# A change to a kernel

A Trainium2 kernel in raw Bass. Each change is traced through the code before it is run; then its result is given, and at the end why.

## The inputs

From the reference program:

~~~python
kernel_name = 'mk_lm_tower_d1_tok_ids1024_r4_e8c4a8'
~~~

The reference program's inputs, by name, type and shape:

~~~text
x: int32 [1, 2048]
L0_tok_weight: float32 [32000, 256]
L0_attn_w_cq: float32 [256, 96]
L0_attn_g_qnorm: float32 [96]
L0_attn_w_dq_nope: float32 [96, 512]
L0_attn_w_dq_rope: float32 [96, 1024]
L0_attn_w_ckv: float32 [256, 32]
L0_attn_g_kvnorm: float32 [32]
L0_attn_w_dk_nope: float32 [32, 512]
L0_attn_w_dv: float32 [32, 512]
L0_attn_w_krope: float32 [256, 64]
L0_attn_w_imp: float32 [256, 1]
L0_attn_w_selk: float32 [256, 1536]
L0_attn_w_selv: float32 [256, 512]
L0_attn_w_wink: float32 [256, 1536]
L0_attn_w_winv: float32 [256, 512]
L0_attn_w_gate: float32 [256, 3]
L0_attn_w_proj: float32 [512, 256]
L0_ffn_router_w: float32 [8, 256]
L0_ffn_w_gate: float32 [8, 512, 256]
L0_ffn_w_up: float32 [8, 512, 256]
L0_ffn_w_down: float32 [8, 256, 512]
~~~

## The kernel

This version passes the check below. Parts that the changes do not touch are left out, as marked.

~~~python
from contextlib import ExitStack
import concourse.bass as bass
from concourse import mybir
F32 = mybir.dt.float32
F32R = mybir.dt.float32r
BF16 = mybir.dt.bfloat16
I32 = mybir.dt.int32
ALU = mybir.AluOpType
ACT = mybir.ActivationFunctionType
AX = mybir.AxisListType
P = 128
T = 2048
C = 256
NT = T // P
KC = C // P
H = 16
NOPE, ROPE, HALF = 32, 64, 32
DQK = NOPE + ROPE
DV = 32
QL, KVL = 96, 32
KEEP = 64
VOCAB = 32000
SCALE = float(DQK) ** -0.5
MASKED = -1.0e30
CH = 512
NJ = T // CH
WINDOW, SELECT, LATENT = 0, 1, 2
NB = 3
GATE = {LATENT: 0, SELECT: 1, WINDOW: 2}
# ... lines 30 to 34 left out
class Count:
    def __init__(self, eng, sem, base=0, after=None):
        self.eng, self.sem, self.base, self.n, self.after = eng, sem, base, 0, after
    def add(self, ins):
        self.n += 1
        return ins.then_inc(self.sem, 1)
    def wait(self):
        self.eng.wait_ge(self.sem, self.base + self.n)
        if self.after is not None:
            self.eng.sem_inc(self.after, 1)
class Signal:
    def __init__(self, sem, per, t0=0, k0=0, prime=None):
        self.sem, self.per, self.t0, self.k0 = sem, per, t0, k0
        self.prime_by = per if prime is None else prime
    def prime(self, eng):
        eng.sem_inc(self.sem, self.prime_by)
    def wait(self, eng, t, k):
        eng.wait_ge(self.sem, self.per * t + (self.prime_by - self.per * self.t0 + k - self.k0 + 1))
    def after(self, ins):
        return ins.then_inc(self.sem, 1)
def embed(nc, g, x, weight):
    ROWS = VOCAB // P
    NCHUNK, BUF = 16, 4
# ... lines 58 to 60 left out
    with ExitStack() as ctx:
# ... lines 62 to 64 left out
        part = tile("abs_part", [P, 2 * NCHUNK])
        tot = tile("abs_tot", [P, 1])
        scale = tile("scale", [P, 4])
        idx = tile("tok_idx", [P, NT], I32)
        rows = tile("tok_rows", [P, NT, C])
# ... lines 70 to 116 left out
        def _(act):
            for n in range(NCHUNK):
# ... lines 119 to 121 left out
                nc.scalar.activation(junk[:], wbuf[:, n % BUF, 0:SPLIT], ACT.Abs,
                                     accum_out=part[:, n:n + 1]).then_inc(s["act"], 1)
            act.wait_ge(s["tern"], 1)
            nc.scalar.activation(h0[:].rearrange("p t c -> p (t c)"), rows[:].rearrange("p t c -> p (t c)"),
                                 ACT.Copy, scale=g.inv[:, 0:1]).then_inc(s["h0"], 1)
# ... lines 127 to 134 left out
        def _(pe):
            pe.wait_ge(s["const"], 1)
            pe.wait_ge(s["scale"], 1)
            nc.tensor.matmul(pt[:, 0:1], g.ones[:], tot[:], start=True, stop=True).then_inc(s["pe"], 1)
        @block.vector
        def _(dve):
# ... lines 141 to 147 left out
            nc.vector.tensor_reduce(tot[:], part[:], axis=AX.X, op=ALU.add).then_inc(s["scale"], 1)
# ... lines 149 to 159 left out
            nc.vector.tensor_tensor(rows[:], rows[:], below[:], ALU.subtract).then_inc(s["tern"], 1)
# ... lines 161 to 178 left out
def project(nc, g, a):
    with ExitStack() as ctx:
# ... lines 181 to 192 left out
        t1 = tile("kr_t1", [DQK, CH])
        t2 = tile("kr_t2", [DQK, CH])
        full = tile("kr_full", [DQK, CH])
        bank = [ctx.enter_context(nc.psum_tensor(f"b_ps{i}", [P, CH], F32)) for i in range(8)]
# ... lines 197 to 201 left out
        def _(sp):
            for lo, w in ((CQ0, a["w_cq"]), (CKV0, a["w_ckv"]), (KR0, a["w_krope"]), (IMP0, a["w_imp"]), (GATE0, a["w_gate"])):
                sp.dma_start(wsm[:, :, lo:lo + w.shape[1]], w.rearrange("(k p) n -> p k n", p=P)).then_inc(s["w"], 16)
            sp.dma_start(wv[:], a["w_winv"].rearrange("(k p) n -> p k n", p=P)).then_inc(s["wd"], 16)
            sp.dma_start(wd[QL:P, :], a["w_dv"]).then_inc(s["wd"], 16)
            sp.dma_start(g.row_dram[0:1, :].rearrange("o (t p) -> p (o t)", p=P), g.rstd[:]).then_inc(s["arst"], 16)
            sp.wait_ge(s["arst"], 16)
            sp.dma_start(g.cos_a[:], g.row_dram[0:1, :].to_broadcast([DQK, T])).then_inc(s["arld"], 16)
# ... lines 210 to 219 left out
        def _(pool):
# ... lines 221 to 223 left out
            pool.dma_start(gains[:, 0:QL], a["g_qnorm"].rearrange("(o n) -> o n", o=1).to_broadcast([P, QL])).then_inc(s["gain"], 16)
            pool.dma_start(gains[:, QL:P], a["g_kvnorm"].rearrange("(o n) -> o n", o=1).to_broadcast([P, KVL])).then_inc(s["gain"], 16)
# ... lines 226 to 246 left out
        def _(pe):
# ... lines 248 to 292 left out
            pe.wait_ge(s["llo"], NJ)
# ... lines 294 to 302 left out
        def _(act):
            act.wait_ge(s["w"], 80)
            nc.scalar.copy(wsm_hi[:], wsm[:]).then_inc(s["whi"], 1)
            for n in range(0, 8, 2):
# ... lines 307 to 310 left out
                nc.scalar.copy(g.uT[:, kc, j * CH:(j + 1) * CH], bank[n % 4][:]).then_inc(s["ut"], 1)
            for t in range(NT):
                act.wait_ge(s["sm"], t + 1)
                nc.scalar.activation(g.sm[:, t, :], bank[4 + t % 2][:, 0:NS], ACT.Copy, scale=g.rstd[:, t:t + 1]).then_inc(s["smev"], 1)
            act.wait_ge(s["wd"], 32)
            nc.scalar.copy(wv_hi[:], wv[:]).then_inc(s["whi"], 1)
            nc.scalar.copy(wd_hi[QL:P, :], wd[QL:P, :]).then_inc(s["whi"], 1)
            for t in range(NT):
                act.wait_ge(s["vps"], t + 1)
                nc.scalar.activation(vt[:, :, t, :], bank[t % 4][:].rearrange("p (h d) -> p h d", h=H), ACT.Copy,
                                     scale=g.rstd[:, t:t + 1]).then_inc(s["vev"], 1)
            act.wait_ge(s["std"], 1)
            nc.scalar.activation(ss[:], ss[:], ACT.Sqrt).then_inc(s["rt"], 1)
            for j in range(NJ):
                act.wait_ge(s["full"], j + 1)
                nc.scalar.copy(g.k1_hi[0:DQK, j * CH:(j + 1) * CH], full[:]).then_inc(s["khi"], 1)
            for j in range(NJ):
                act.wait_ge(s["lt"], j + 1)
                nc.scalar.copy(g.lat_hi[:, j * CH:(j + 1) * CH], bank[j % 2][:]).then_inc(s["lhi"], 1)
            act.wait_ge(s["vst"], 16)
            for t in range(NT):
                act.wait_ge(s["v1ps"], t + 1)
                nc.scalar.copy(vt[:, :, t, :], bank[t % 4][:].rearrange("p (h d) -> p h d", h=H)).then_inc(s["v1ev"], 1)
        @block.vector
        def _(dve):
# ... lines 336 to 345 left out
            nc.vector.tensor_tensor(wd_lo[QL:P, :], wd[QL:P, :], wd_hi[QL:P, :].bitcast(F32), ALU.subtract).then_inc(s["wlo"], 1)
# ... lines 347 to 350 left out
            nc.vector.tensor_scalar(krot[:, :, NOPE:NOPE + HALF], g.sm[:, :, KR0 + HALF:KR0 + ROPE], -1.0, None, ALU.mult).then_inc(s["rot"], 1)
            nc.vector.tensor_copy(krot[:, :, NOPE + HALF:DQK], g.sm[:, :, KR0:KR0 + HALF]).then_inc(s["rot"], 1)
# ... lines 353 to 371 left out
            for j in range(NJ):
                c = slice(j * CH, (j + 1) * CH)
                dve.wait_ge(s["kt"], 2 * j + 1)
                nc.vector.tensor_tensor(t1[:], bank[4][0:DQK, :], g.cos[:, c], ALU.mult).then_inc(s["kt1"], 1)
                dve.wait_ge(s["kt"], 2 * j + 2)
                nc.vector.tensor_tensor(t2[:], bank[5][0:DQK, :], g.sin[:, c], ALU.mult).then_inc(s["kt1"], 1)
# ... lines 378 to 380 left out
                nc.vector.tensor_tensor(full[:], t1[:], t2[:], ALU.add).then_inc(s["full"], 1)
                dve.wait_ge(s["khi"], j + 1)
                dve.wait_ge(s["full"], j + 1)
                nc.vector.tensor_tensor(g.k1_lo[:, c], full[:], g.k1_hi[0:DQK, c].bitcast(F32), ALU.subtract).then_inc(s["klo"], 1)
# ... lines 385 to 389 left out
def select(nc, g, a):
    with ExitStack() as ctx:
# ... lines 392 to 394 left out
        before = tile("before", [P, T], BF16)
# ... lines 396 to 415 left out
        bank = [ctx.enter_context(nc.psum_tensor(f"s_ps{i}", [P, CH], F32)) for i in range(8)]
# ... lines 417 to 420 left out
        def _(sp):
            sp.dma_start(srow[:], g.row_dram[1:2, :].to_broadcast([P, T])).then_inc(s["row"], 16)
# ... lines 423 to 482 left out
        def _(act):
            act.wait_ge(s["ge"], 1)
            nc.scalar.activation(gm[:, 2:5], g.gates[:], ACT.Exp, bias=gm[:, 0:1], accum_out=gm[:, 1:2]).then_inc(s["gx"], 1)
            act.wait_ge(s["ks"], 4)
            nc.scalar.copy(g.vs[:], bank[6][0:KEEP, :].rearrange("p (h d) -> p h d", h=H)).then_inc(s["vsc"], 1)
            act.wait_ge(s["kt"], 1)
            act.wait_ge(s["c1"], 2)
            for n in range(2):
                nc.scalar.copy(khi[0:DQK, 8 * n:8 * n + 8, 0:KEEP], bank[n][0:DQK, :].rearrange("p (h k) -> p h k", h=8)).then_inc(s["khi"], 1)
            act.wait_ge(s["vsc"], 1)
        @block.vector
        def _(dve):
# ... lines 495 to 545 left out
            nc.vector.tensor_tensor(krt[:, :, NOPE + HALF:DQK], kt3[:], kt4[:], ALU.add).then_inc(s["rope"], 1)
# ... lines 547 to 551 left out
def units():
    out = []
    for b in (WINDOW, LATENT):
        out += [(b, j, k) for j in range(NJ) for k in range(4 * j + 4)]
    return out + [(SELECT, j, 0) for j in range(NJ)]
UNITS = units()
NU = len(UNITS)
HU = NU // 2 - 2
def side_tasks():
    proj = lambda what: [(what, j, rot) for j in range(NJ) for rot in (0, 1)]
    mx = lambda b: [("max", b, q, c) for q in range(NT) for c in range(q // 4 + 1)]
    at = {}
# ... lines 564 to 573 stand in the diff
ALL_SIDE = [t for i in sorted(SIDE) for t in SIDE[i]]
OWN = [t for t in ALL_SIDE if t[0] == "k1" or t in (("v", LATENT), ("v", SELECT), ("neg", 0)) or t[:2] == ("max", LATENT)]
PJ = {t: n for n, t in enumerate(t for t in ALL_SIDE if t[0] not in ("max", "v"))}
MX = {t: n for n, t in enumerate(t for t in ALL_SIDE if t[0] == "max")}
PJ_OWN = sum(t in OWN for t in PJ)
MX_OWN = sum(t in OWN for t in MX)
# ... lines 580 to 587 stand in the diff
        q_hi = [tile(f"q_hi{i}", [QA, T], F32R) for i in range(2)]
        q_lo = [tile(f"q_lo{i}", [DQK, T], F32R) for i in range(2)]
        kw_hi, kw_lo = tile("kw_hi", [QA, T], F32R), tile("kw_lo", [DQK, T], F32R)
        ks_hi = [tile(f"ks_hi{i}", [QA, P], F32R) for i in range(2)]
# ... lines 592 to 612 stand in the diff
        ps_m = [ctx.enter_context(nc.psum_tensor(f"ps_m{i}", [P, CH], F32)) for i in range(2)]
        ps_p = ctx.enter_context(nc.psum_tensor("ps_p", [P, CH], F32))
        sem = lambda n: ctx.enter_context(nc.semaphore("h_" + n))
        scores = Signal(sem("scores"), NU)
        p_full = Signal(sem("p_full"), NU)
        p_up = Signal(sem("p_up"), NU)
        lo_pool = Signal(sem("lo_pool"), len(LO_POOL))
# ... lines 620 to 627 stand in the diff
        pj = Signal(sem("pj"), len(PJ), -1, PJ_OWN, PJ_OWN)
        pj_read = Signal(sem("pj_read"), len(PJ), -1, PJ_OWN, PJ_OWN)
        mx = Signal(sem("mx"), len(MX), -1, MX_OWN, MX_OWN)
        mx_read = Signal(sem("mx_read"), len(MX), -1, MX_OWN, MX_OWN)
        roped = Signal(sem("roped"), 8, -1)
        r_full = Signal(sem("r_full"), 8, -1)
        r_up = Signal(sem("r_up"), 8, -1)
        r_lo = Signal(sem("r_lo"), 8, -1)
        nmax = Signal(sem("nmax"), 2, -1, 1)
        nmax_t = Signal(sem("nmax_t"), 2, -1, 1)
        built = Signal(sem("built"), 1, -1)
        s = {k: sem(k) for k in ("rows_w", "rows_l", "raw", "v_w", "v_l", "ks", "store", "wb", "wz", "mz", "kwz", "ones", "passed", "pe_passed", "dve_passed", "sp_passed")}
        block = ctx.enter_context(nc.Block())
        k_hi = {LATENT: [g.k1_hi] * 2, WINDOW: [kw_hi] * 2, SELECT: ks_hi}
# ... lines 642 to 652 stand in the diff
            b, j, k = UNITS[i]
            return (max(0, k - 4 * j) * P if b != SELECT else 0), (KEEP if b == SELECT else P)
        def lower_done(eng, h, i):
            i, back = (i, 0) if i >= 0 else (i + NU, 1)
            if i in LO_DVE:
                lo_dve.wait(eng, h, LO_DVE.index(i) - back * len(LO_DVE))
            else:
                lo_pool.wait(eng, h, LO_POOL.index(i) - back * len(LO_POOL))
        def load_raw(sp, h):
            sp.dma_start(raw_q[:, 0:NOPE], a["w_dq_nope"][:, bass.ds(h * NOPE, NOPE)]).then_inc(s["raw"], 16)
            sp.dma_start(raw_q[:, NOPE:DQK], a["w_dq_rope"][:, bass.ds(h * ROPE, ROPE)]).then_inc(s["raw"], 16)
# ... lines 664 to 670 stand in the diff
            sp.dma_start(ks_lo[par][:].bitcast(F32), g.ks_dram[bass.ds(h, 1), QA:QA + DQK, :].rearrange("o r k -> (o r) k")).then_inc(s["ks"], 16)
        def store_rows(sp, t, n, par):
            nmax_t.wait(sp, t, n)
            sp.sem_inc(s["sp_passed"], 1)
            for r, b in enumerate((LATENT,) if n == 0 else (WINDOW, SELECT)):
                sp.dma_start(q_hi[par][DQK + b:DQK + b + 1, :].bitcast(F32).rearrange("o (t q) -> o t q", q=P),
                             nm_t[r * NT:(r + 1) * NT, :].bitcast(F32)).then_inc(s["rows_l" if n == 0 else "rows_w"], 16)
# ... lines 678 to 712 stand in the diff
            w = Count(pool, s["wb"], NWB * (t + 1), after=s["passed"])
            pool.wait_ge(s["raw"], 64 * (t + 2))
            if not isinstance(t, int) or t >= 0:
                pj.wait(pool, t, PJ[("k1", NJ - 1)])
            pool.sem_inc(s["passed"], 1)
            w.add(nc.gpsimd.tensor_copy(wq[0][:, 0, :], raw_q[:]))
            w.add(nc.gpsimd.tensor_copy(wkw[0][:, :, 0, :], raw_kw[:]))
            w.wait()
            w.add(nc.gpsimd.tensor_copy(wk1[0][QL:P, 0:NOPE], raw_k1[QL:P, :]))
            w.wait()
            w.add(nc.gpsimd.tensor_tensor(wq[1][:, 0, :], raw_q[:], wq[0][:, 0, :].bitcast(F32), ALU.subtract))
# ... lines 724 to 736 left out
            pool.sem_inc(built.sem, 1)
# ... lines 738 to 741 left out
        def rope_sum(pool, task, t, par):
            n = rope_number(task)
            if n is not None:
                roped.wait(pool, t, n)
                r_lo.wait(pool, t, n - 2)
                r_full.after(nc.gpsimd.tensor_tensor(full[:, n % 2, :], t1[:, n % 2, :], t2[:, n % 2, :], ALU.add))
        def rope_rest(pool, task, t, par):
            n = rope_number(task)
            if n is not None:
                hi, lo = dst(task[0], par)
                c = slice(task[1] * CH, (task[1] + 1) * CH)
                r_up.wait(pool, t, n)
                r_lo.after(nc.gpsimd.tensor_tensor(lo[0:DQK, c], full[:, n % 2, :], hi[0:DQK, c].bitcast(F32), ALU.subtract))
        def lower(eng, h, i, own):
            c, rows = width(i)
# ... lines 757 to 770 stand in the diff
            nc.gpsimd.memset(mpart[:], -3.0e38).then_inc(s["mz"], 1)
            for b in ORDER:
                nc.gpsimd.memset(vals[b][:, :, 2 * DV:P].bitcast(F32), 1.0).then_inc(s["ones"], 1)
# ... lines 774 to 776 left out
            for t in wk1:
                nc.gpsimd.memset(t[QL:P, :].bitcast(F32), 0.0).then_inc(s["wz"], 1)
            nc.gpsimd.tensor_copy(kw_hi[DQK:QA, :], g.onehot[DQK:QA, WINDOW:WINDOW + 1].to_broadcast([NB, T])).then_inc(s["kwz"], 1)
# ... lines 780 to 783 left out
            for n, t in enumerate(tasks):
                rope_sum(pool, t, -1, 0)
# ... lines 786 to 794 stand in the diff
                        lower(pool, h, i, lo_pool)
# ... lines 796 to 812 stand in the diff
            if n is not None:
                r_full.wait(act, t, n)
# ... lines 815 to 836 stand in the diff
                mid()
            nc.tensor.matmul(out, hi[0:rows] if rows else hi, xlo, start=False, stop=False)
            return nc.tensor.matmul(out, lo, xhi[0:rows] if rows else xhi, start=False, stop=True)
# ... lines 840 to 842 left out
        def pe_task(pe, task, t, par):
            if task[0] == "v":
                return
            if task[0] == "max":
                _, b, q, c = task
                n = MX[task]
                if task == FIRST_MX[b]:
                    if b == LATENT:
                        k1.wait(pe, t, 3)
                    else:
                        r_up.wait(pe, t, 7 if b == WINDOW else 3)
                    if b == SELECT:
                        pe.wait_ge(s["ks"], 32 * (t + 2))
                mx_read.wait(pe, t, n - 2)
# ... lines 857 to 871 left out
            if task == ("q", 0, 0):
                built.wait(pe, t, 0)
            pj_read.wait(pe, t, n - 1)
# ... lines 875 to 887 left out
            else:
                nmax.wait(pe, t, task[1])
                pe.sem_inc(s["pe_passed"], 1)
                rows = NT * (1 + task[1])
                last = nc.tensor.transpose(ps_p[0:rows, 0:P], nm[:, 0:rows], g.ident[:])
            pj.after(last)
        def pe_scores(pe, h, par, i):
            b, j, k = UNITS[i]
            if i == 0:
                r_lo.wait(pe, h - 1, 7)
                pe.wait_ge(s["rows_w"], 32 * (h + 1))
            if i == HU:
                k1.wait(pe, h, 3)
                pe.wait_ge(s["rows_l"], 16 * (h + 1))
            col, _ = width(i)
            d = col // P
            diag = b != SELECT and k >= 4 * j
            p_up.wait(pe, h, i - 3)
            qs, ks = slice(j * CH + col, (j + 1) * CH), slice(k * P, (k + 1) * P)
            bank = ps_s[i % 3]
            mid = (lambda: nc.tensor.matmul(bank[:, col:col + P], g.ident16[:], g.mask_kq[:], start=False, stop=False)) if diag else None
            aug = DQK + b + 1
            scores.after(three(bank[:, col:CH], k_hi[b][par][0:aug, ks], k_lo[b][par][:, ks], q_hi[par][0:aug, qs], q_lo[par][:, qs], mid, DQK))
        def pe_values(pe, h, par, i):
            b, j, k = UNITS[i]
            n = 4 * ORDER.index(b) + j
            if j == 0 and k == 0:
                v_split[b].wait(pe, h - 1 if b == WINDOW else h, 0)
# ... lines 916 to 921 stand in the diff
            pv.after(nc.tensor.matmul(ps_o[n % 2][:, c:CH], w, p_lo[0:rows, i % SLOTS, c:CH], start=False,
                                      stop=output_of(i) is not None))
        @block.tensor
        def _(pe):
            for sg in (scores, pv, pj, mx):
                sg.prime(pe)
            pe.wait_ge(s["kwz"], 1)
            pe.wait_ge(s["wz"], 6)
            pe.wait_ge(s["ones"], 3)
# ... lines 931 to 945 stand in the diff
                up, done = v_up[b], v_split[b]
                if b == SELECT:
                    src = g.vs[:, bass.ds(t, 1), :]
# ... lines 949 to 955 stand in the diff
                up.wait(dve, t, 0)
                done.after(nc.vector.tensor_tensor(vals[b][:, :, DV:2 * DV], src, vals[b][:, :, 0:DV].bitcast(F32), ALU.subtract))
                return
            if task[0] == "max":
                _, b, q, c = task
                n = MX[task]
                mx.wait(dve, t, n)
                bank = ps_m[n % 2]
                if b == SELECT:
# ... lines 965 to 972 left out
            if task[0] in ("q", "kw"):
# ... lines 974 to 977 left out
                if rot == 0:
                    r_full.wait(dve, t, r - 2)
                pj.wait(dve, t, n)
                pj_read.after(nc.vector.tensor_tensor((t1, t2)[rot][:, r % 2, :], ps_p[0:DQK, :], tab[rot][:, c], ALU.mult))
                if rot:
                    pj_read.wait(dve, t, n)
                    dve.sem_inc(roped.sem, 1)
            elif task[0] == "k1":
# ... lines 986 to 988 left out
                k1c.wait(dve, t, task[1])
                pj_read.after(nc.vector.tensor_tensor(g.k1_lo[0:NOPE, c], ps_p[0:NOPE, :], g.k1_hi[0:NOPE, c].bitcast(F32), ALU.subtract))
                pj_read.wait(dve, t, n)
                dve.sem_inc(k1.sem, 1)
            else:
                last_mx = max(m for task_, m in MX.items() if task_[1] == (LATENT if task[1] == 0 else WINDOW))
                mx_read.wait(dve, t, last_mx)
                nmax.after(nc.vector.tensor_reduce(nm[:, 0:NT], mpart[:], axis=AX.X, op=ALU.max, negate=True))
# ... lines 997 to 999 left out
                elif not (isinstance(t, int) and t < 0):
                    dve.wait_ge(s["rows_l"], 16 * (t + 1))
                rows = NT * (1 + task[1])
                pj_read.after(nc.vector.tensor_copy(nm_t[0:rows, :], ps_p[0:rows, 0:P]))
                pj_read.wait(dve, t, n)
                dve.sem_inc(nmax_t.sem, 1)
        def dve_output(dve, h, par, i):
            out = output_of(i)
# ... lines 1008 to 1058 stand in the diff
        x2 = tile("x2", [P, NT, C])
        logit = tile("logit", [P, NT, E])
        sc = {n: tile("sm_" + n, [P, NT, E]) for n in ("hot1", "hot2", "rest", "dist", "fac", "keep", "ex", "tie", "order")}
        top = {n: tile("st_" + n, [P, NT]) for n in ("m1", "m2", "t", "sum", "w1", "w2")}
        bank = [ctx.enter_context(nc.psum_tensor(f"m_ps{i}", [P, CH], F32)) for i in range(8)]
        s = {k: ctx.enter_context(nc.semaphore("m_" + k)) for k in
             ("o0", "o1", "w", "rw", "h0", "whi", "wlo", "ohi", "olo", "y", "h1", "v", "var", "rt", "x2", "xt", "xhi", "xlo", "lg", "ord", "ex", "exd")}
# ... lines 1066 to 1080 stand in the diff
        def _(pool):
            for k in range(KC):
                pool.dma_start(rw[:, k, :], a["router_w"][:, k * P:(k + 1) * P].rearrange("e p -> p e")).then_inc(s["rw"], 16)
            nc.gpsimd.iota(sc["order"][:], pattern=[[0, NT], [-1, E]], base=E, channel_multiplier=0,
                           allow_small_or_imprecise_dtypes=True).then_inc(s["ord"], 1)
            pool.wait_ge(s["ord"], 1)
# ... lines 1087 to 1093 stand in the diff
                    pe.wait_ge(s["h1"], t - 1)
                for k in range(KB):
                    for i, (l, w) in enumerate(((o_hi, wp_hi), (o_hi, wp_lo), (o_lo, wp_hi))):
                        last = nc.tensor.matmul(bank[2 + t % 2][:, 0:C], l[:, n % 2, k, c], w[:, k, :],
                                                start=(k == 0 and i == 0), stop=(k == KB - 1 and i == 2))
# ... lines 1099 to 1103 left out
            for n in range(8):
                kc, j = divmod(n, NJ)
# ... lines 1106 to 1115 left out
                        last = nc.tensor.matmul(bank[0][:, t * E:(t + 1) * E], l[:, kc, t * P:(t + 1) * P], w[:, kc, :],
                                                start=(kc == 0 and n == 0), stop=(kc == KC - 1 and n == 2))
# ... lines 1118 to 1131 stand in the diff
            for n in range(8):
                kc, j = divmod(n, NJ)
                act.wait_ge(s["xt"], n + 1)
                nc.scalar.copy(g.x_hi[:, kc, j * CH:(j + 1) * CH], bank[4 + n % 4][:]).then_inc(s["xhi"], 1)
            for n in range(2):
                act.wait_ge(s["ex"], n + 1)
                nc.scalar.activation(sc["ex"][:], sc["dist"][:], ACT.Exp, scale=-1.0).then_inc(s["exd"], 1)
        @block.vector
        def _(dve):
            v = Count(dve, s["v"])
            dve.wait_ge(s["whi"], 2)
            nc.vector.tensor_tensor(wp_lo[:], wp[:], wp_hi[:].bitcast(F32), ALU.subtract).then_inc(s["wlo"], 1)
            nc.vector.tensor_tensor(rw_lo[:], rw[:], rw_hi[:].bitcast(F32), ALU.subtract).then_inc(s["wlo"], 1)
            dve.wait_ge(s["h0"], 16)
# ... lines 1146 to 1161 stand in the diff
            v.wait()
            for t in range(NT):
# ... lines 1164 to 1167 left out
            v.add(nc.vector.reciprocal(rstd[:], rstd[:]))
# ... lines 1169 to 1184 left out
            def gate(scores, m, hot, weight, n, banned):
# ... lines 1186 to 1201 left out
                dve.sem_inc(s["ex"], 1)
# ... lines 1203 to 1213 left out
def experts(nc, g, a, out):
    with ExitStack() as ctx:
# ... lines 1216 to 1218 left out
        wt = [[tile(f"wt{i}_{n}", [P, 6, CH], F32R) for n in ("hi", "lo")] for i in range(2)]
        sg = tile("silu", [P, 2, CH])
# ... lines 1221 to 1247 left out
        def transposes(pe, e, par):
            pe.wait_ge(s["raw"], 48 * (e + 1))
            for b in range(6):
                pe.wait_ge(s["wlo"], 6 * e + b + 1)
                for q in range(4):
                    if b < 4:
                        src = raw["gu"[b // 2]][:, q, (b % 2) * P:(b % 2 + 1) * P]
                    else:
                        f = 2 * (b - 4) + q // 2
                        src = raw["d"][:, q % 2, f * P:(f + 1) * P]
                    last = nc.tensor.transpose(ps_t[b % 2][:, q * P:(q + 1) * P], src, g.ident[:])
                last.then_inc(s["tr"], 1)
        def gate_up(pe, e, par, n):
            hi, lo = wt[par]
# ... lines 1262 to 1264 left out
            for f in range(FB):
                i = n * FB + f
                cols = slice(f * P, (f + 1) * P)
                for ps, m, sem, free in ((ps_g, 0, "g", "silu"), (ps_u, 2, "u", "hm")):
# ... lines 1269 to 1273 left out
                    last.then_inc(s[sem], 1)
        def down(pe, e, par, n):
            hi, lo = wt[par]
            pe.wait_ge(s["lo"], 2 + NG * e + FB * (n + 1))
# ... lines 1278 to 1303 left out
        def _(act):
            act.sem_inc(s["silu"], 2)
            def upper_weights(e, par):
                for b in range(6):
                    act.wait_ge(s["tr"], 6 * e + b + 1)
                    nc.scalar.copy(wt[par][0][:, b, :], ps_t[b % 2][:]).then_inc(s["whi"], 1)
            def upper(e, i):
# ... lines 1311 to 1313 left out
                nc.scalar.copy(h_hi[:, n % 2, f, :], hm[:, i % 2, :]).then_inc(s["hi"], 1)
            def expert(e, par, prep):
                for i in range(NG):
                    act.wait_ge(s["g"], NG * e + i + 1)
                    act.wait_ge(s["hm"], NG * e + i + 1)
                    nc.scalar.activation(sg[:, i % 2, :], ps_g[i % 2][:], ACT.Silu).then_inc(s["silu"], 1)
# ... lines 1320 to 1331 left out
        def _(pool):
            pool.sem_inc(s["lo"], 2)
            def expert(e):
                for i in range(NG):
                    n, f = divmod(i, FB)
                    pool.wait_ge(s["hi"], NG * e + i + 1)
                    nc.gpsimd.tensor_tensor(h_lo[:, n % 2, f, :], hm[:, i % 2, :], h_hi[:, n % 2, f, :].bitcast(F32), ALU.subtract).then_inc(s["lo"], 1)
# ... lines 1339 to 1341 left out
        def _(dve):
            dve.sem_inc(s["wlo"], 2)
            dve.sem_inc(s["hm"], 2)
            dve.sem_inc(s["acc"], 2)
            dve.sem_inc(s["y"], 8)
# ... lines 1347 to 1356 left out
            def expert(e, par, prep):
                for n in range(NJ):
                    for f in range(FB):
# ... lines 1360 to 1362 left out
                        dve.wait_ge(s["lo"], NG * e + i + 1)
                        nc.vector.tensor_tensor(hm[:, i % 2, :], sg[:, i % 2, :], ps_u[i % 2][:], ALU.mult).then_inc(s["hm"], 1)
# ... lines 1365 to 1370 left out
            with dve.Fori(0, LOOP // 2) as pair:
                expert(2 * pair, 0, True)
                expert(2 * pair + 1, 1, True)
# ... lines 1374 to 1377 left out
def layer(nc, a, out):
    g = Tiles()
    g.h0_dram = nc.dram_tensor("h0_scratch", [P, NT * C], F32).ap()
# ... lines 1381 to 1387 stand in the diff
        g.ident16, g.mask_qk, g.mask_kq = tile("ident16", [P, P], BF16), tile("mask_qk", [P, P], BF16), tile("mask_kq", [P, P], BF16)
        g.inv, g.rstd, g.imp, g.gates = tile("inv", [P, 1]), tile("rstd", [P, NT]), tile("imp", [P, NT]), tile("gates", [P, 3])
        g.onehot = tile("onehot", [QA, NB])
        g.vs = tile("v_sel", [KEEP, H, DV])
        early = tile("early", [P, NT * (C + NS)])
        g.early = early
        g.U = early[:, 0:NT * C].rearrange("p (t c) -> p t c", c=C)
        g.sm = early[:, NT * C:NT * (C + NS)].rearrange("p (t n) -> p t n", n=NS)
# ... lines 1396 to 1443 left out
~~~

## The check

Each version is built for the chip and then run in the instruction-level simulator with its race detector on. The run must end, and the outputs must be finite and agree with the reference within bounds. A version can fail by a data race, a semaphore race, a deadlock, NaN or inf, wrong values, a read of memory that it has not written, or a refusal by the build. The simulator fills memory that was never written with NaN and refuses most reads of bytes that still belong to an earlier tile. The race detector takes semaphore waits and drains, with what follows from them, as order. Queue order serves between TensorE's matmuls and transposes, except in the row-tile case below; on another engine it does not order a compute instruction's write after an earlier compute instruction's read, whatever the distance. It also counts as data races, when nothing orders them, two engines on one PSUM bank and 32-partition quadrant, reads included; two matmuls from different row tiles of one tiling mode into one bank and quadrant; and two Pool instructions in which different Q7 cores both read or both write the same 16 partitions, the cores being counted from each operand's start partition. A wait on an engine's compute instruction covers its earlier compute instructions. Most reads of SBUF or PSUM bytes last written under another tensor's name are refused, padding included.

## Change 1, to the kernel above

~~~diff
--- before.py
+++ after.py
@@ -564,10 +564,11 @@
     def spread(tasks, lo, hi):
         for n, t in enumerate(tasks):
             at.setdefault(lo + n * (hi - lo) // len(tasks), []).append(t)
-    spread([("v", LATENT)] + [("k1", j) for j in range(NJ)] + mx(LATENT) + [("neg", 0)], 0, 32)
+    spread([("k1", j) for j in range(NJ)] + mx(LATENT) + [("neg", 0)], 0, 32)
+    spread([("v", LATENT)], 12, 13)
     spread(proj("q"), 32, 40)
-    spread(proj("kw") + [("v", WINDOW)] + [("max", SELECT, n, 0) for n in range(2)], 40, 49)
-    spread(mx(WINDOW), 49, 78)
+    spread(proj("kw") + [("max", SELECT, n, 0) for n in range(2)] + [("v", WINDOW)], 40, 50)
+    spread(mx(WINDOW), 50, 78)
     spread([("neg", 1), ("v", SELECT)], 78, 79)
     return at
 SIDE = side_tasks()
@@ -580,8 +581,10 @@
 ROPED = [(w, j) for w in ("q", "kw") for j in range(NJ)]
 LO_DVE = [i for i in range(NU) if i % 4 == 3]
 LO_POOL = [i for i in range(NU) if i not in LO_DVE]
-PV_LAG = 3
-SLOTS = 4
+PV_LAG = 4
+OUT_LAG = PV_LAG + 1
+SLOTS = 5
+NPROB = 3
 def attend(nc, g, a):
     with ExitStack() as ctx:
         tile = lambda n, s, d=F32: ctx.enter_context(nc.sbuf_tensor(n, s, d))
@@ -592,21 +595,20 @@
         ks_lo = [tile(f"ks_lo{i}", [DQK, P], F32R) for i in range(2)]
         vals = {WINDOW: tile("v_win", [P, NT, P], F32R), LATENT: tile("v_lat", [P, NT, P], F32R), SELECT: tile("v_one", [KEEP, 1, P], F32R)}
         p_hi, p_lo = tile("p_hi", [P, SLOTS, CH], F32R), tile("p_lo", [P, SLOTS, CH], F32R)
-        rr = tile("inv_sum", [2 * DV, 2, CH])
+        ot = tile("o_sum", [P, CH])
         part = lambda lo, n: g.early[:, lo:lo + n * CH].rearrange("p (n c) -> p n c", c=CH)
-        prob = part(0, 2)
-        t1, t2, full = part(2 * CH, 2)[0:DQK], part(4 * CH, 2)[0:DQK], part(6 * CH, 2)[0:DQK]
-        ot = g.early[0:2 * DV, 8 * CH:12 * CH]
-        v_raw = {WINDOW: g.early[:, 12 * CH:13 * CH].rearrange("p (t d) -> p t d", d=DV),
-                 LATENT: g.early[:, 13 * CH:14 * CH].rearrange("p (t d) -> p t d", d=DV)}
+        prob = part(0, NPROB)
+        t1, t2, full = (part((NPROB + n) * CH, 2)[0:DQK] for n in (0, 2, 4))
+        raw_o, sums = part((NPROB + 6) * CH, 2), part((NPROB + 8) * CH, 2)
+        v_raw = part((NPROB + 10) * CH, 1)[:, 0, :].rearrange("p (t d) -> p t d", d=DV)
         mpart = tile("max_part", [P, NT, NJ])
         nm = tile("neg_max", [P, 2 * NT])
         nm_t = tile("neg_max_t", [2 * NT, P], F32R)
-        raw_q = tile("raw_q", [DQK, DQK])
-        raw_k1 = tile("raw_k1", [P, NOPE])
+        raw_qk = tile("raw_qk", [P, DQK])
+        raw_q, raw_k1 = raw_qk[0:QL, :], raw_qk[:, 0:NOPE]
         raw_kw = tile("raw_kw", [P, KC, DQK])
-        wq = [tile(f"wq_{n}", [QL, 2, DQK], F32R) for n in ("hi", "lo")]
-        wk1 = [tile(f"wk1_{n}", [P, DQK], F32R) for n in ("hi", "lo")]
+        wqk = [tile(f"wqk_{n}", [P, 2, DQK], F32R) for n in ("hi", "lo")]
+        wq, wk1 = [w[0:QL] for w in wqk], [w[:, 0, :] for w in wqk]
         wkw = [tile(f"wkw_{n}", [P, KC, 2, DQK], F32R) for n in ("hi", "lo")]
         ps_s = [ctx.enter_context(nc.psum_tensor(f"ps_s{i}", [P, CH], F32)) for i in range(3)]
         ps_o = [ctx.enter_context(nc.psum_tensor(f"ps_o{i}", [P, CH], F32)) for i in range(2)]
@@ -620,8 +622,11 @@
         lo_dve = Signal(sem("lo_dve"), len(LO_DVE))
         pv = Signal(sem("pv"), NU)
         o_read = Signal(sem("o_read"), 12)
-        inv = Signal(sem("inv"), 12)
-        o_add = Signal(sem("o_add"), 8)
+        s_read = Signal(sem("s_read"), 12)
+        lower_read = Signal(sem("lower_read"), 12)
+        inv = Signal(sem("inv"), 3)
+        norm = Signal(sem("norm"), 3)
+        done = Signal(sem("done"), 3)
         v_split = {b: Signal(sem(f"v_split{b}"), 1, t0=(-1 if b == WINDOW else 0)) for b in (WINDOW, LATENT, SELECT)}
         v_up = {b: Signal(sem(f"v_up{b}"), 1, t0=(-1 if b == WINDOW else 0)) for b in (WINDOW, LATENT, SELECT)}
         k1c, k1 = Signal(sem("k1_hi"), NJ), Signal(sem("k1"), NJ)
@@ -642,11 +647,15 @@
         k_lo = {LATENT: [g.k1_lo] * 2, WINDOW: [kw_lo] * 2, SELECT: ks_lo}
         ORDER = (WINDOW, LATENT, SELECT)
         def heads(eng, head):
+            head(0, 0, False, True)
             with eng.Fori(0, H // 2 - 1) as pair:
-                head(2 * pair, 0, True)
-                head(2 * pair + 1, 1, True)
-            head(H - 2, 0, True)
-            head(H - 1, 1, False)
+                head(2 * pair + 1, 1, True, True)
+                head(2 * pair + 2, 0, True, True)
+            head(H - 1, 1, True, False)
+        def lagged(h, par, i, lag, prev):
+            if i >= lag:
+                return h, par, i - lag
+            return (h - 1, 1 - par, i - lag + NU) if prev else None
         def side(i, nxt):
             return [t for t in SIDE.get(i, ()) if nxt or t in OWN]
         def width(i):
@@ -664,7 +673,7 @@
             sp.dma_start(raw_k1[QL:P, :], a["w_dk_nope"][:, bass.ds(h * NOPE, NOPE)]).then_inc(s["raw"], 16)
             sp.dma_start(raw_kw[:], a["w_wink"].rearrange("(k p) n -> p k n", p=P)[:, :, bass.ds(h * DQK, DQK)]).then_inc(s["raw"], 16)
         def load_v(sp, h, b):
-            sp.dma_start(v_raw[b].rearrange("p t d -> p (t d)"), g.v_dram[0 if b == LATENT else 1, bass.ds(h, 1)].rearrange("o p n -> (o p) n")
+            sp.dma_start(v_raw.rearrange("p t d -> p (t d)"), g.v_dram[0 if b == LATENT else 1, bass.ds(h, 1)].rearrange("o p n -> (o p) n")
                          ).then_inc(s["v_l" if b == LATENT else "v_w"], 16)
         def load_ks(sp, h, par):
             sp.dma_start(ks_hi[par][:].bitcast(F32), g.ks_dram[bass.ds(h, 1), 0:QA, :].rearrange("o r k -> (o r) k")).then_inc(s["ks"], 16)
@@ -678,35 +687,38 @@
         @block.sync
         def _(sp):
             sp.sem_inc(s["store"], 16)
+            load_raw(sp, 0)
             load_v(sp, 0, WINDOW)
+            load_ks(sp, 0, 0)
+            v_split[WINDOW].wait(sp, -1, 0)
             load_v(sp, 0, LATENT)
-            load_ks(sp, 0, 0)
-            load_raw(sp, 0)
-            built.wait(sp, -1, 0)
-            load_raw(sp, 1)
             store_rows(sp, -1, 1, 0)
-            def head(h, par, nxt):
+            def store(h):
+                done.wait(sp, h, 2)
+                sp.sem_inc(s["sp_passed"], 1)
+                sp.dma_start(g.o_dram[bass.ds(h, 1)].rearrange("o r q -> (o r) q"), ot[:]).then_inc(s["store"], 16)
+            def head(h, par, prev, nxt):
                 if nxt:
-                    v_split[WINDOW].wait(sp, h - 1, 0)
+                    built.wait(sp, h - 1, 0)
                     sp.sem_inc(s["sp_passed"], 1)
-                    load_v(sp, h + 1, WINDOW)
+                    load_raw(sp, h + 1)
+                if prev:
+                    store(h - 1)
+                if nxt:
                     pv.wait(sp, h, -1)
                     sp.sem_inc(s["sp_passed"], 1)
                     load_ks(sp, h + 1, 1 - par)
                     v_split[LATENT].wait(sp, h, 0)
                     sp.sem_inc(s["sp_passed"], 1)
-                    load_v(sp, h + 1, LATENT)
+                    load_v(sp, h + 1, WINDOW)
                 store_rows(sp, h, 0, par)
                 if nxt:
-                    built.wait(sp, h, 0)
+                    v_split[WINDOW].wait(sp, h, 0)
                     sp.sem_inc(s["sp_passed"], 1)
-                    if not (isinstance(h, int) and h + 2 >= H):
-                        load_raw(sp, h + 2)
+                    load_v(sp, h + 1, LATENT)
                     store_rows(sp, h, 1, 1 - par)
-                o_add.wait(sp, h, 7)
-                sp.sem_inc(s["sp_passed"], 1)
-                sp.dma_start(g.o_dram[bass.ds(h, 1)].rearrange("o r q -> (o r) q"), ot).then_inc(s["store"], 16)
             heads(sp, head)
+            store(H - 1)
             sp.wait_ge(s["store"], 16 + 16 * H)
         NWB = 14
         def build_weights(pool, t):
@@ -757,14 +769,14 @@
             p_up.wait(eng, h, i)
             pv.wait(eng, h, i - SLOTS)
             ns = nc.gpsimd if own is lo_pool else nc.vector
-            own.after(ns.tensor_tensor(p_lo[0:rows, i % SLOTS, c:CH], prob[0:rows, i % 2, c:CH],
+            own.after(ns.tensor_tensor(p_lo[0:rows, i % SLOTS, c:CH], prob[0:rows, i % NPROB, c:CH],
                                        p_hi[0:rows, i % SLOTS, c:CH].bitcast(F32), ALU.subtract))
         def output_of(i):
             b, j, k = UNITS[i]
             return (4 * ORDER.index(b) + j, j, b) if b == SELECT or k == 4 * j + 3 else None
         @block.gpsimd
         def _(pool):
-            for sg in (lo_pool, o_add, r_full, r_lo, built):
+            for sg in (lo_pool, r_full, r_lo, built):
                 sg.prime(pool)
             for t in wq + wkw:
                 nc.gpsimd.memset(t[:].bitcast(F32), 0.0).then_inc(s["wz"], 1)
@@ -786,9 +798,9 @@
                 if n:
                     rope_rest(pool, tasks[n - 1], -1, 0)
             rope_rest(pool, tasks[-1], -1, 0)
-            def head(h, par, nxt):
-                for i in range(NU + PV_LAG + 1):
-                    if nxt and i < NU + 4:
+            def head(h, par, prev, nxt):
+                for i in range(NU + 3 if nxt else NU):
+                    if nxt:
                         for t in SIDE.get(i - 1, ()):
                             rope_sum(pool, t, h, 1 - par)
                     if i in LO_POOL:
@@ -796,17 +808,8 @@
                     if nxt:
                         for t in SIDE.get(i - 3, ()):
                             rope_rest(pool, t, h, 1 - par)
-                    if nxt and i == 8:
+                    if nxt and i == 12:
                         build_weights(pool, h)
-                    u = i - PV_LAG - 1
-                    out = output_of(u) if 0 <= u < NU else None
-                    if out and out[0] >= 4:
-                        n, j, b = out
-                        c = slice(j * CH, (j + 1) * CH)
-                        o_read.wait(pool, h, n)
-                        if n >= 8:
-                            o_add.wait(pool, h, n - 4 - 4)
-                        o_add.after(nc.gpsimd.tensor_tensor(ot[:, c], ot[:, c], rr[:, n % 2, :], ALU.add))
             heads(pool, head)
         def round_up(act, task, t, par):
             n = rope_number(task)
@@ -815,22 +818,36 @@
                 r_up.after(nc.scalar.copy(dst(task[0], par)[0][0:DQK, task[1] * CH:(task[1] + 1) * CH], full[:, n % 2, :]))
         @block.scalar
         def _(act):
-            for sg in (p_full, p_up, r_up):
+            for sg in (p_full, p_up, r_up, s_read, lower_read):
                 sg.prime(act)
             for t in ALL_SIDE:
                 round_up(act, t, -1, 0)
-            def head(h, par, nxt):
+            def read_sums(h, par, i):
+                out = output_of(i)
+                if out:
+                    n, j, b = out
+                    slot = (par + n // NJ) % 2
+                    pv.wait(act, h, i)
+                    done.wait(act, h, n // NJ - 2)
+                    lower_read.after(nc.scalar.copy(raw_o[j * DV:(j + 1) * DV, slot, :], ps_o[n % 2][DV:2 * DV, :]))
+                    s_read.after(nc.scalar.copy(sums[j * DV:(j + 1) * DV, slot, :], ps_o[n % 2][2 * DV:3 * DV, :]))
+            def head(h, par, prev, nxt):
                 for i in range(NU):
                     c, rows = width(i)
                     scores.wait(act, h, i)
-                    lower_done(act, h, i - 2)
-                    p_full.after(nc.scalar.activation(prob[0:rows, i % 2, c:CH], ps_s[i % 3][0:rows, c:CH], ACT.Exp, scale=SCALE))
+                    lower_done(act, h, i - NPROB)
+                    p_full.after(nc.scalar.activation(prob[0:rows, i % NPROB, c:CH], ps_s[i % 3][0:rows, c:CH], ACT.Exp, scale=SCALE))
                     pv.wait(act, h, i - SLOTS)
                     p_up.after(nc.scalar.activation(p_hi[0:rows, i % SLOTS, c:CH], ps_s[i % 3][0:rows, c:CH], ACT.Exp, scale=SCALE))
                     if nxt:
                         for t in SIDE.get(i - 2, ()):
                             round_up(act, t, h, 1 - par)
+                    back = lagged(h, par, i, OUT_LAG, prev)
+                    if back:
+                        read_sums(*back)
             heads(act, head)
+            for i in range(NU - OUT_LAG, NU):
+                read_sums(H - 1, 1, i)
         def three(out, hi, lo, xhi, xlo, mid=None, rows=None):
             nc.tensor.matmul(out, hi, xhi, start=True, stop=False)
             if mid:
@@ -916,6 +933,7 @@
             lower_done(pe, h, i)
             if k == 0:
                 o_read.wait(pe, h, n - 2)
+                s_read.wait(pe, h, n - 2)
             c, rows = width(i)
             w = vals[b][:, k if b != SELECT else 0, :]
             nc.tensor.matmul(ps_o[n % 2][:, c:CH], w, p_hi[0:rows, i % SLOTS, c:CH], start=(k == 0), stop=False)
@@ -931,15 +949,17 @@
             for t in ALL_SIDE:
                 if t not in OWN:
                     pe_task(pe, t, -1, 0)
-            def head(h, par, nxt):
-                for i in range(NU + PV_LAG):
-                    if i < NU:
-                        pe_scores(pe, h, par, i)
+            def head(h, par, prev, nxt):
+                for i in range(NU):
+                    pe_scores(pe, h, par, i)
                     for t in side(i, nxt):
                         pe_task(pe, t, h, par if t in OWN else 1 - par)
-                    if i >= PV_LAG:
-                        pe_values(pe, h, par, i - PV_LAG)
+                    back = lagged(h, par, i, PV_LAG, prev)
+                    if back:
+                        pe_values(pe, *back)
             heads(pe, head)
+            for i in range(NU - PV_LAG, NU):
+                pe_values(pe, H - 1, 1, i)
         def dve_task(dve, task, t, par):
             if task[0] == "v":
                 b = task[1]
@@ -949,7 +969,7 @@
                     pv.wait(dve, t, -1)
                     dve.sem_inc(s["dve_passed"], 1)
                 else:
-                    src = v_raw[b]
+                    src = v_raw
                     pv.wait(dve, t, -5 if b == LATENT else HU - 1) if not (isinstance(t, int) and t < 0) else None
                     dve.wait_ge(s["v_l" if b == LATENT else "v_w"], 16 * (t + 1 if b == LATENT else t + 2))
                 up.after(nc.vector.tensor_copy(vals[b][:, :, 0:DV], src))
@@ -1008,51 +1028,61 @@
             if out is None:
                 return
             n, j, b = out
+            br = n // NJ
+            slot = (par + br) % 2
             bank = ps_o[n % 2]
             pv.wait(dve, h, i)
-            o_read.wait(dve, h, n - 2)
-            if n < 2:
-                o_add.wait(dve, h, n - 2)
-            elif n >= 6:
-                o_add.wait(dve, h, n - 6)
-            inv.after(nc.vector.reciprocal(rr[:, n % 2, :], bank[2 * DV:P, :]))
-            inv.wait(dve, h, n)
-            c = slice(j * CH, (j + 1) * CH)
-            if n == 0:
+            lower_read.wait(dve, h, n)
+            rows = raw_o[j * DV:(j + 1) * DV, slot, :]
+            o_read.after(nc.vector.tensor_tensor(rows, bank[0:DV, :], rows, ALU.add))
+            if j < NJ - 1:
+                return
+            o_read.wait(dve, h, n)
+            s_read.wait(dve, h, n)
+            inv.after(nc.vector.reciprocal(sums[:, slot, :], sums[:, slot, :]))
+            inv.wait(dve, h, br)
+            if br == 0:
                 dve.wait_ge(s["store"], 16 * (h + 1))
-            o_read.after(nc.vector.scalar_tensor_tensor(ot[:, c] if n < 4 else rr[:, n % 2, :], bank[0:2 * DV, :], g.gates[0:2 * DV, GATE[b]:GATE[b] + 1],
-                                                        rr[:, n % 2, :], ALU.mult, ALU.mult))
+            norm.after(nc.vector.scalar_tensor_tensor(ot[:] if br == 0 else raw_o[:, slot, :], raw_o[:, slot, :], g.gates[:, GATE[b]:GATE[b] + 1],
+                                                      sums[:, slot, :], ALU.mult, ALU.mult))
+            norm.wait(dve, h, br)
+            if br == 0:
+                dve.sem_inc(done.sem, 1)
+            else:
+                done.wait(dve, h, br - 1)
+                done.after(nc.vector.tensor_tensor(ot[:], ot[:], raw_o[:, slot, :], ALU.add))
         @block.vector
         def _(dve):
-            for sg in (lo_dve, o_read, inv, k1c, k1, pj_read, mx_read, roped, nmax, nmax_t, *v_split.values(), *v_up.values()):
+            for sg in (lo_dve, o_read, inv, norm, done, k1c, k1, pj_read, mx_read, roped, nmax, nmax_t, *v_split.values(), *v_up.values()):
                 sg.prime(dve)
             dve.wait_ge(s["mz"], 1)
             dve.wait_ge(s["ones"], 3)
             for t in ALL_SIDE:
                 if t not in OWN:
                     dve_task(dve, t, -1, 0)
-            def head(h, par, nxt):
-                for i in range(NU + PV_LAG):
+            def head(h, par, prev, nxt):
+                for i in range(NU):
                     for t in side(i, nxt):
                         dve_task(dve, t, h, par if t in OWN else 1 - par)
                     if i in LO_DVE:
                         lower(dve, h, i, lo_dve)
-                    if i >= PV_LAG:
-                        dve_output(dve, h, par, i - PV_LAG)
+                    back = lagged(h, par, i, OUT_LAG, prev)
+                    if back:
+                        dve_output(dve, *back)
             heads(dve, head)
+            for i in range(NU - OUT_LAG, NU):
+                dve_output(dve, H - 1, 1, i)
 def mix(nc, g, a):
     with ExitStack() as ctx:
         tile = lambda n, s, d=F32: ctx.enter_context(nc.sbuf_tensor(n, s, d))
-        KB = H // 2
-        OC = 2 * P
-        NO = T // OC
-        o = tile("o_in", [P, 2, KB, OC])
+        KB = H * DV // P
+        o = tile("o_in", [P, 2, KB, CH])
         h0 = tile("h0_again", [P, NT, C])
         wp = tile("wp", [P, KB, C])
         wp_hi, wp_lo = tile("wp_hi", [P, KB, C], F32R), tile("wp_lo", [P, KB, C], F32R)
         rw = tile("rw", [P, KC, E])
         rw_hi, rw_lo = tile("rw_hi", [P, KC, E], F32R), tile("rw_lo", [P, KC, E], F32R)
-        o_hi, o_lo = tile("o_hi", [P, 2, KB, OC], F32R), tile("o_lo", [P, 2, KB, OC], F32R)
+        o_hi, o_lo = tile("o_hi", [P, 2, KB, CH], F32R), tile("o_lo", [P, 2, KB, CH], F32R)
         stats = tile("bn", [P, NT, 6])
         mv = tile("bn_mv", [P, NT, 2])
         rstd = tile("rstd2", [P, NT])
@@ -1066,15 +1096,13 @@
         block = ctx.enter_context(nc.Block())
         @block.sync
         def _(sp):
-            pairs = a["w_proj"].rearrange("(k two r) n -> two r k n", two=2, r=DV)
-            for r in range(4):
-                sp.dma_start(wp[r * DV:(r + 1) * DV], pairs[r // 2]).then_inc(s["w"], 16)
-            for n in range(NO):
+            sp.dma_start(wp[:], a["w_proj"].rearrange("(k p) n -> p k n", p=P)).then_inc(s["w"], 16)
+            heads = g.o_dram.rearrange("(k f) (j r) q -> f j r k q", f=P // DV, j=NJ)
+            for n in range(NJ):
                 if n >= 2:
                     sp.wait_ge(s["olo"], n - 1)
-                for k in range(2):
-                    sp.dma_start(o[k * 2 * DV:(k + 1) * 2 * DV, n % 2], g.o_dram[:, :, n * OC:(n + 1) * OC].rearrange(
-                        "(k two) r q -> two r k q", two=2)[k]).then_inc(s["o%d" % (n % 2)], 16)
+                for f in range(P // DV):
+                    sp.dma_start(o[f * DV:(f + 1) * DV, n % 2], heads[f, n]).then_inc(s["o%d" % (n % 2)], 16)
                 if n == 0:
                     sp.dma_start(h0[:].rearrange("p t c -> p (t c)"), g.h0_dram).then_inc(s["h0"], 16)
         @block.gpsimd
@@ -1087,7 +1115,7 @@
         @block.tensor
         def _(pe):
             def out_product(t):
-                n, m = divmod(t, OC // P)
+                n, m = divmod(t, CH // P)
                 c = slice(m * P, (m + 1) * P)
                 pe.wait_ge(s["olo"], n + 1)
                 if t >= 2:
@@ -1118,14 +1146,14 @@
             last.then_inc(s["lg"], 1)
         @block.scalar
         def _(act):
-            act.wait_ge(s["w"], 64)
+            act.wait_ge(s["w"], 16)
             act.wait_ge(s["rw"], 32)
             nc.scalar.copy(wp_hi[:], wp[:]).then_inc(s["whi"], 1)
             nc.scalar.copy(rw_hi[:], rw[:]).then_inc(s["whi"], 1)
-            for n in range(NO):
-                act.wait_ge(s["o%d" % (n % 2)], 32 * (n // 2 + 1))
+            for n in range(NJ):
+                act.wait_ge(s["o%d" % (n % 2)], 64 * (n // 2 + 1))
                 if n >= 2:
-                    act.wait_ge(s["y"], 2 * (n - 1))
+                    act.wait_ge(s["y"], 4 * (n - 1))
                 nc.scalar.copy(o_hi[:, n % 2], o[:, n % 2]).then_inc(s["ohi"], 1)
             act.wait_ge(s["var"], 1)
             nc.scalar.activation(rstd[:], rstd[:], ACT.Sqrt).then_inc(s["rt"], 1)
@@ -1146,16 +1174,16 @@
             def residual(t):
                 dve.wait_ge(s["y"], t + 1)
                 nc.vector.tensor_tensor(g.h1[:, t, :], bank[2 + t % 2][:, 0:C], h0[:, t, :], ALU.add).then_inc(s["h1"], 1)
-            for n in range(NO):
+            for n in range(NJ):
                 dve.wait_ge(s["ohi"], n + 1)
                 if n >= 2:
-                    dve.wait_ge(s["y"], 2 * (n - 1))
+                    dve.wait_ge(s["y"], 4 * (n - 1))
                 nc.vector.tensor_tensor(o_lo[:, n % 2], o[:, n % 2], o_hi[:, n % 2].bitcast(F32), ALU.subtract).then_inc(s["olo"], 1)
                 if n:
-                    residual(2 * n - 2)
-                    residual(2 * n - 1)
-            residual(NT - 2)
-            residual(NT - 1)
+                    for t in range(4 * n - 4, 4 * n):
+                        residual(t)
+            for t in range(NT - 4, NT):
+                residual(t)
             for t in range(NT):
                 dve.wait_ge(s["h1"], t + 1)
                 v.add(nc.vector.bn_stats(stats[:, t, :], g.h1[:, t, :]))
@@ -1381,7 +1409,7 @@
     g.row_dram = nc.dram_tensor("row_scratch", [2, T], F32).ap()
     g.v_dram = nc.dram_tensor("v_scratch", [2, H, P, NT * DV], F32).ap()
     g.ks_dram = nc.dram_tensor("ks_scratch", [H, QA + DQK, P], F32).ap()
-    g.o_dram = nc.dram_tensor("o_scratch", [H, 2 * DV, T], F32).ap()
+    g.o_dram = nc.dram_tensor("o_scratch", [H, P, CH], F32).ap()
     with ExitStack() as ctx:
         tile = lambda n, s, d=F32: ctx.enter_context(nc.sbuf_tensor(n, s, d))
         g.ident, g.ones = tile("ident", [P, P]), tile("ones", [P, P])
~~~

### Trace

1. The diff in order.
- side_tasks: v LATENT moves to index 12; the kw group is reordered and spread over 40..50; mx(WINDOW) over 50..78.
- Constants: PV_LAG 3→4, OUT_LAG=5, SLOTS 4→5, NPROB=3.
- Tiles: rr goes and ot [P,CH] comes; prob, t1, t2, full, raw_o, sums and one v_raw are cut from g.early; raw_q/raw_k1 share raw_qk, and wq/wk1 share wqk.
- Signals: s_read, lower_read, norm and done are new, inv is per 3, o_add goes.
- heads: head 0 is peeled and flag prev is added; lagged() carries the tail units into the next head.
- SP: load order, single v_raw, store(h-1) inside head h.
- Pool: prob index changes, output adds removed, build at i=12.
- ACT: prob waits, read_sums. PE: s_read wait and lagged values. DVE: new output stage and lagged outputs.
- mix and o_dram: layout [H,P,CH], KB=4, semaphore counts 16, 64 and 4.

2. Unit counts. WINDOW and LATENT each have 4+8+12+16 = 40 units and SELECT has 4, so NU=84 and HU=40. The last k1 task sits at 3*32//45=2. v WINDOW is task 10 of 11, at 40+100//11=49. There DVE waits for pv 39, which PE issues at iteration 43, so no cycle forms.

3. Does g.early still hold everything? prob takes chunks 0-2, t1 3-4, t2 5-6, full 7-8, raw_o 9-10, sums 11-12, v_raw 13. The old code also ended at chunk 14, so the size holds and nothing overlaps.

4. Can the single v_raw be overwritten early? The order is WINDOW 0, `v_split[WINDOW].wait(sp, -1, 0)`, LATENT 0. In head h it is `v_split[LATENT].wait(sp, h, 0)`, WINDOW h+1, `v_split[WINDOW].wait(sp, h, 0)`, LATENT h+1. v_split follows the second read of src, and `up.wait` precedes that read, so both reads are finished. In the preamble DVE needs v_w=16, which SP requests before its wait.

5. Raw weights. raw_q is rows 0-95 and raw_k1[QL:P] is rows 96-127, so they are disjoint; wq and wk1 split the same way. load_raw(h+1) follows built(h-1), whose wait value is (h-1)+3. Build h wants raw ≥ 64*(h+2), which loads 0..h+1 supply.

6. Space in attend: p_hi and p_lo +4096, rr to ot −2048, raw −128, weights −768, so +1152 bytes per partition. The persistent tiles are partly in left-out lines, so the total cannot be formed.

7. prob has three slots and 84%3=0. For i=0, slot 0 was last used by unit 81; `lower_done(act, h, i - NPROB)` asks for −3, which is 81. The rotation continues correctly over the head boundary.

8. Does the five-slot ring of p_hi/p_lo also continue? 84%5=4. At the end of a head, units 79, 80, 81, 82, 83 use slots 4, 0, 1, 2, 3. In the next head, unit 0 uses slot 0, unit 1 slot 1, unit 2 slot 2, unit 3 slot 3. The previous user of slot 0 is therefore unit 80. The guard is `pv.wait(act, h, i - SLOTS)`, and with i=0 it is k=−5: 84h+(84−5+1)=84h+80. That is the prime of 84 plus 84(h−1)+80 increments, so units 0..79 of head h−1. Unit 80 is not covered.
In mid head, i=20 uses slot 0, the previous user is 15 and the wait is for pv 15: right. Only the boundary is off by one. Units 1, 2 and 3 also wait for 80, 81, 82 while 81, 82, 83 own their slots.

9. Is unit 80 consumed before ACT writes? PE in head h, i=0: `pe_scores(pe, h, par, 0)` comes first, then side tasks, then `pe_values` for lagged unit 0−4+84=80. That matmul reads `p_hi[0:rows, i % SLOTS, c:CH]`, slot 0. ACT unit 0 needs scores(h,0), which precedes pv(80) in PE's queue, plus lower 81 of the old head and pv 79. None of these follows pv(80). SELECT has rows 0..63 and unit 0 has all 128 rows with column 0 onward, so the bytes overlap.
Could an earlier ACT wait cover it? read_sums in ACT iteration 83 of head h−1 waits for pv 78, and read_sums(79) comes after the p_up write and waits only for 79. side(0) holds k1 tasks, whose round_up has no rope number and lies later. Nothing closes it.

10. The same for p_lo: Pool's lower(0) has `p_up.wait(eng, h, i)` and `pv.wait(eng, h, i - SLOTS)`, again only 79, and writes p_lo slot 0 that pv(80) reads. The old code had SLOTS=4 with 84%4=0 and drained each head's values before the next, so the formula was sound there.

11. Does anything stop earlier, in head 0? For unit 0 of head 0 there is no previous head; the value is 80 against a prime of 84. o_read and s_read for n=0 ask for −2, met by primes of 12. The first exposed write is at head 1, unit 0.

12. Output stage. ACT reads ps_o partitions 32-63 and 64-95, DVE partitions 0-31: different quadrants. PE waits for o_read and s_read of n−2, and s_read follows lower_read on ACT. The DVE add has one PSUM and one SBUF input, so the Trainium skill's warning about two SBUF inputs in different quadrants does not apply. The final multiply has both at partition 0.

13. Deadlock check: PE unit 82 at iteration 2 needs o_read n=8, which DVE gives at iteration 1 after ACT's read_sums(80) at iteration 1; that needs pv 80 from PE iteration 0. PE unit 0 at iteration 4 needs n=10, DVE iteration 3. The chain advances. ot is rewritten at br=0 after store ≥ 16*(h+1), and SP issues store(h−1) before any wait on head h's later work.

14. mix: row 32f+r of k-block k is head 4k+f, matching w_proj "(k p)". Four DMAs per chunk give 64, and four y per chunk fit 4*(n−1).

15. Weighing: the hidden space total is a small uncertainty. The ring of five slots over 84 units leaves ACT's p_hi write, and the p_lo write, unordered against the matmuls of units 80-83 at every head boundary. Overwritten probabilities could also give wrong values, but the missing order exists on every schedule and the race detector meets it first. The forecast is a data race.

Verdict before the run: it fails with a data race (chance of passing: 3 in 100).

### Result

The version failed with a data race.

~~~text
RaceCondition: Single-core race (core 0)
READ(p_hi) without proper synchronization with prior op WRITE(p_hi) which is Activation instruction #302, but this READ is only synchronized with Activation instructions through #300.
Prior Instruction I-3428 : ACT Activation wait:S[h_pv]>=R[Activation_tmp_3425] out=[dt.float32r@p_hi_set:[[2560, 128], [1, 512]]] in=[dt.float32@ps_s0_set:[[512, 128], [1, 512]], 0, 0.10206207261596575, 0] func=ActivationFunctionType.Exp  update:S[h_p_up]++1
Current Instruction I-6844 :  PE Matmult wait:S[h_s_read]>=R[PE_tmp_6840] out=[dt.float32@ps_o0_set:[[512, 128], [1, 512]]] in=[dt.float32r@p_hi_set:[[2560, 64], [1, 512]], dt.float32r@v_one_set:[[128, 64], [1, 128]]] start_tensor_calc=True stop_tensor_calc=False tile_size=(64, 128) tile_position=(0, 0) 
~~~

## Trying a fix

Steps 8 to 10 found this fault. `v_one` and `ps_o0` mark the matmul as SELECT unit 80; Activation #302 is unit 0's `p_hi` write, and the read is covered only through #300. Both ring guards must wait for the previous head's actual slot user.

~~~diff
--- before.py
+++ after.py
@@ -657,4 +657,6 @@
                 return h, par, i - lag
             return (h - 1, 1 - par, i - lag + NU) if prev else None
+        def slot_free(eng, h, i):
+            pv.wait(eng, h, i - (SLOTS if i >= NU % SLOTS else NU % SLOTS))
         def side(i, nxt):
             return [t for t in SIDE.get(i, ()) if nxt or t in OWN]
@@ -768,5 +770,5 @@
             c, rows = width(i)
             p_up.wait(eng, h, i)
-            pv.wait(eng, h, i - SLOTS)
+            slot_free(eng, h, i)
             ns = nc.gpsimd if own is lo_pool else nc.vector
             own.after(ns.tensor_tensor(p_lo[0:rows, i % SLOTS, c:CH], prob[0:rows, i % NPROB, c:CH],
@@ -838,5 +840,5 @@
                     lower_done(act, h, i - NPROB)
                     p_full.after(nc.scalar.activation(prob[0:rows, i % NPROB, c:CH], ps_s[i % 3][0:rows, c:CH], ACT.Exp, scale=SCALE))
-                    pv.wait(act, h, i - SLOTS)
+                    slot_free(act, h, i)
                     p_up.after(nc.scalar.activation(p_hi[0:rows, i % SLOTS, c:CH], ps_s[i % 3][0:rows, c:CH], ACT.Exp, scale=SCALE))
                     if nxt:
~~~

Units 0 to 3 now wait for pv 80 to 83; unit 4 keeps pv 83, later than its slot's user 79. The tightest new chain is ACT unit 1: pv 81 needs s_read 7, which ACT issues at the end of iteration 0, so it advances; units 2 and 3 follow likewise. Head 0 is met by the prime. No space is added. The remaining risk is a fault later in the run that the race hid. Chance of passing: 80 in 100.

The patched version passed the check.

The pass confirms the boundary count. The patch cures the fault: it keeps five slots and the lag, and gives up only the early overwrite at a head's start. "Both ring guards must wait" is too strong: `lower` first waits for `p_up` of its unit, which follows ACT's mended wait, so ACT's hunk orders `p_lo` as well. No run tested either hunk alone, and the patched version was not run on a chip.

## Why change 1 failed

The rule that decides the case is the check's: two engines' accesses to the same bytes, at least one of them a write, must be ordered by semaphore waits or drains, or by what follows from them. The arithmetic comes from the code. Before the change 84 divided by the four slots, and each head's values were drained before the next head.

A chip would be exposed too: the overview skill page calls unsynced concurrent access to the same memory by independent engines a real hazard (not run).

The trace in hindsight. The forecast was right, by the true cause. Step 8 decided it with the remainder of the ring, and step 9 with the place of the late matmul in PE's queue.

Step 9 has one false phrase: "read_sums in ACT iteration 83 of head h−1 waits for pv 78". `output_of(78)` is None, since LATENT j=3 ends at unit 79, so `read_sums` waits for nothing there. The wait for pv 78 in that iteration is the ring's own `pv.wait(act, h, i - SLOTS)`; the finding stands.

The missing order on `p_lo` in step 10 is real by the same count (not reported by a run) and absent from the patched version. Step 6 left the space total open: the result shows that the build accepted it. Step 13's view that no deadlock forms is borne out by the patched version, which ran to its end even with the longer waits.

To carry over. When a change alters a ring's slot count or lets a loop's last units run inside the next trip, check that the units per trip are a multiple of the slot count, or that the waits at the boundary cover the slot's real last user.
